# A change to a kernel

A Trainium2 kernel in raw Bass. Each change is traced through the code before it is run; then its result is given, and at the end why.

## The inputs

From the reference program:

~~~python
kernel_name = 'mk_gnn_ffn_d2_gnn_r8_2027c5'
~~~

The reference program's inputs, by name, type and shape:

~~~text
x: float32 [1250, 512]
src: int32 [41250]
dst: int32 [41250]
L0_gnn_wc: float32 [512, 512]
L0_gnn_wn: float32 [512, 512]
L0_gnn_bias: float32 [512]
L0_ffn_ln_g: float32 [512]
L0_ffn_ln_b: float32 [512]
L0_ffn_Wq: float32 [512, 512]
L0_ffn_Wk: float32 [512, 512]
L0_ffn_Wv: float32 [512, 512]
L0_ffn_Wo: float32 [512, 512]
L0_ffn_qn_g: float32 [64]
L0_ffn_kn_g: float32 [64]
L0_ffn_gate_W: float32 [512, 8]
L0_ffn_gate_b: float32 [8]
L0_ffn_W1: float32 [8, 512, 256]
L0_ffn_b1: float32 [8, 256]
L0_ffn_W2: float32 [8, 256, 512]
L0_ffn_b2: float32 [8, 512]
L1_gnn_W_self: float32 [512, 512]
L1_gnn_W_neigh: float32 [512, 512]
L1_gnn_bias: float32 [512]
L1_gnn_gamma: float32 [512]
L1_gnn_beta: float32 [512]
L1_ffn_pos_w: float32 [512, 1, 3]
L1_ffn_pos_b: float32 [512]
L1_ffn_qkv_w: float32 [1536, 512]
L1_ffn_qkv_b: float32 [1536]
L1_ffn_wo_w: float32 [512, 512]
L1_ffn_wo_b: float32 [512]
~~~

## The kernel

This version passes the check below. Parts that the changes do not touch are left out, as marked.

~~~python
from contextlib import ExitStack
import concourse.bass as bass
from concourse import mybir
F32 = mybir.dt.float32
F16 = mybir.dt.float16
F32R = mybir.dt.float32r
I32 = mybir.dt.int32
ALU = mybir.AluOpType
ACT = mybir.ActivationFunctionType
AX_X = mybir.AxisListType.X
P = 128
N = 1250
NT = (N + P - 1) // P
NP = NT * P
TAIL = N - (NT - 1) * P
D = 512
KD = D // P
H = 8
DH = D // H
HP = H // 2
NE = 41250
ET = (NE + P - 1) // P
EG = (ET + P - 1) // P
# ... lines 24 to 43 left out
BANK = 512
# ... lines 45 to 63 left out
def graph_in(nc, m, io, space, wc, own, hi, lo, ahead):
# ... lines 65 to 84 left out
    for t in range(ET):
        for kind, at in (("cols", cols_at), ("own", own_at)):
            if t in at:
                side[kind, at[t]] = len(order)
                order.append((kind, at[t]))
# ... lines 90 to 93 left out
    with ExitStack() as ctx:
        s = Stage(nc, m, ctx, "gi")
        (s_made, s_zeroed, s_blank, s_edges, s_nodes, s_small, s_wc, s_base, s_split, s_flag, s_keyed, s_cols,
         s_lined, s_flagged, s_onehot, s_used, s_closed, s_drained, s_flipped, s_kept, s_shift, s_mean, s_var, s_inv,
# ... lines 98 to 101 left out
        raw = space("raw", 69632, [P, 2, EG, P], I32)
        part = space("part", 72704, [P, 2, EG, P], I32)
        key = space("key", 75776, [P, 4, EG, P])
        ends = space("ends", 81920, [P, 3, EG * P])
# ... lines 106 to 108 left out
        tile_i = space("tile_i", 96992, [P, EG], I32)
        base = space("base", 97024, [P, EG])
        worst = space("worst", 97056, [P, 3])
# ... lines 112 to 117 left out
        ps_f = s.psum("ps_f", [P, 3 * BANK])
        ps_s = s.psum("ps_s", [P, 2, BANK])
        ps_w = ps_s[0:1, 0, :]
# ... lines 121 to 125 left out
        def _(sp):
            sp.wait_ge(s_blank, 2)
            for n, name in enumerate(("src", "dst")):
                e = io[name]
                for g in range(EG):
                    rows = min(P, full - g * P)
                    sp.dma_start(raw[0:rows, n, g, :], e[g * P * P:(g * P + rows) * P].rearrange(
# ... lines 133 to 138 stand in the diff
                sp.dma_start(vec[:, :], io[small].rearrange("(a d) -> a d", a=1).broadcast_to([P, D])
                             ).then_inc(s_small, 16)
            sp.dma_start(m.v_b[:, :], io["L1_ffn_qkv_b"][2 * D:3 * D].rearrange("(a d) -> a d", a=1)
                         .broadcast_to([P, D])).then_inc(s_small, 16)
            for dst, src in ahead[1]:
# ... lines 144 to 147 left out
        def _(pool):
            pool.iota(tile_i[:, :], [[P, EG]], base=0, channel_multiplier=1).then_inc(s_made, 1)
            pool.memset(m.identf[:, :], 0.0).then_inc(s_made, 1)
            pool.wait_ge(s_made, 2)
            pool.affine_select(out=m.identf[:, :], in_=m.identf[:, :], compare_op=ALU.not_equal, fill=1.0,
# ... lines 153 to 166 left out
            pool.tensor_tensor(m.shift[:, :], st[:, 1, :], m.scale[:, :], ALU.mult).then_inc(s_scaled, 1)
# ... lines 168 to 171 left out
        def _(dve):
            dve.memset(raw[:, 0, :, :], AWAY).then_inc(s_blank, 1)
            dve.memset(raw[:, 1, :, :], N - 1).then_inc(s_blank, 1)
            dve.memset(m.X[:, NT - 1, :], 0.0).then_inc(s_zeroed, 1)
            dve.memset(none[:, :], 0.0).then_inc(s_blank, 1)
            dve.wait_ge(s_made, 1)
            dve.tensor_scalar(tile_i[:, :], tile_i[:, :], SLOPE, None, ALU.mult).then_inc(s_base, 1)
# ... lines 179 to 181 left out
            dve.tensor_scalar(base[:, :], tile_i[:, :], float(-REACH), 0.0, ALU.add, ALU.max).then_inc(s_base, 1)
            dve.wait_ge(s_base, 3)
            dve.tensor_scalar(base[:, :], base[:, :], float(N - WIN), None, ALU.min).then_inc(s_base, 1)
            dve.wait_ge(s_made, 4)
            dve.tensor_copy(m.ruler[:, :], ruler_i[:, :]).then_inc(s_base, 1)
            dve.tensor_copy(m.ident16[:, :], m.identf[:, :]).then_inc(s_base, 1)
            dve.wait_ge(s_edges, 16 * 2 * (EG + 1))
            dve.tensor_scalar(part[:, 0, :, :], raw[:, 0, :, :], P - 1, None, ALU.bitwise_and).then_inc(s_split, 1)
            dve.tensor_scalar(part[:, 1, :, :], raw[:, 0, :, :], 7, None, ALU.arith_shift_right).then_inc(s_split, 1)
            dve.wait_ge(s_base, 4)
# ... lines 192 to 208 stand in the diff
            dve.tensor_scalar(flag[:, 1:2], flag[:, 0:1], -1e6, None, ALU.is_gt).then_inc(s_flag, 1)
# ... lines 210 to 216 stand in the diff
            def one_hot(u, b_of, m_of, width):
                dve.tensor_scalar(hot_b[:, u, :], m.ruler[:, 0:P], b_of, None, ALU.is_equal)
                dve.tensor_scalar(hot_m[:, u, 0:width], m.ruler[:, 0:width], m_of, None, ALU.is_equal
                                  ).then_inc(s_onehot, 1)
            def invert():
                dve.wait_ge(s_var, NT + 1)
# ... lines 223 to 228 stand in the diff
                    with dve.Fori(chunks[0], chunks[-1] + 1) as c:
                        with dve.Fori(0, ET) as t:
                            dve.wait_ge(s_used, c * ET + t + 1)
                            one_hot(0, ends[:, 0, bass.ds(t, 1)], ends[:, 2, bass.ds(t, 1)], CW)
                        dve.wait_ge(s_used, c * ET + ET + 1)
                        dve.tensor_scalar(ends[:, 2, :], ends[:, 2, :], float(-CW), None, ALU.add
                                          ).then_inc(s_shift, 1)
                        dve.wait_ge(s_shift, c + 1)
            with dve.Else():
                for t in range(ET):
# ... lines 239 to 242 left out
                    one_hot(t % HOTS, ends[:, 0, t:t + 1], ends[:, 1, t:t + 1], WIN * NT)
        @block.tensor
        def _(pe):
            def flip(j):
                if j:
                    pe.wait_ge(s_kept, j)
                for a in range(NT):
                    mm = pe.matmul(ps_f[:, a * P:(a + 1) * P], m.AT[:, a, j * P:(j + 1) * P], m.ident16[:, :],
                                   start=True, stop=True)
                mm.then_inc(s_flipped, 1)
            def open_side(kind, n):
                v = side[kind, n]
# ... lines 255 to 257 left out
            def turn_rows(t):
                bank = open_side("cols", t)
                pe.wait_ge(s_rows, t + 1)
                for k in range(KD):
                    mm = pe.transpose(bank[:, k * P:(k + 1) * P], xn[:, t % XR, k * P:(k + 1) * P], m.identf[:, :])
# ... lines 263 to 270 left out
                mm.then_inc(s_side, 1)
            def beside(t):
                if t in cols_at:
                    turn_rows(cols_at[t])
# ... lines 275 to 288 stand in the diff
            pe.wait_ge(s_flagged, 1)
# ... lines 290 to 295 stand in the diff
                        pe.wait_ge(s_drained, c - CHUNKS + 1)
                    pe.matmul(bank[:, 0:CW], none[:, :], m.ruler[:, 0:CW], start=True, stop=False)
                    with pe.Fori(0, ET) as t:
                        pe.wait_ge(s_onehot, t + (c * ET + 1))
# ... lines 300 to 331 left out
                    for c0, j in flips_at.get(t, ()):
                        pe.wait_ge(s_drained, c0 + 1)
                        flip(j)
        @block.scalar
# ... lines 336 to 341 stand in the diff
            act.dma_start(m.X[0:TAIL, NT - 1, :], x[(NT - 1) * P:N, :]).then_inc(s_nodes, 16)
            def mean():
                act.wait_ge(s_nodes, 64)
                for t in range(NT):
                    act.activation(hi[:, t, :], m.X[:, t, :], ACT.Copy, accum_out=st[:, 0, t:t + 1]
# ... lines 347 to 349 left out
            def variance(ts):
                act.wait_ge(s_mean, NT + 1)
                for t in ts:
                    act.activation(hi[:, t, :], m.X[:, t, :], ACT.Square, bias=st[:, 1, t:t + 1],
# ... lines 354 to 359 left out
            def normed(t):
# ... lines 361 to 364 left out
                act.activation(xn[:, t % XR, :], m.X[:, t, :], ACT.Identity, bias=m.shift[:, t:t + 1],
                               scale=m.scale[:, t:t + 1]).then_inc(s_rows, 1)
                act.wait_ge(s_rows, t + 1)
                act.copy(hi[:, t, :], xn[:, t % XR, :]).then_inc(s_high, 1)
            def keep_cols(t):
# ... lines 370 to 373 left out
                act.copy(xt[:, t % XT, :, :], ps_s[:, v % 2, :].rearrange("p (k c) -> p k c", k=KD)
                         ).then_inc(s_side_kept, 1)
            def keep_own(t):
                v = side["own", t]
                act.wait_ge(s_side, v + 1)
                act.copy(own[:, t, :], ps_s[:, v % 2, :]).then_inc(s_side_kept, 1)
            def keep_flip(j):
                act.wait_ge(s_flipped, j + 1)
                act.activation(m.A[:, j, :], ps_f[:, 0:NP], ACT.Copy, accum_out=m.deg_d[:, j:j + 1]
                               ).then_inc(s_kept, 1)
            for t in range(ET):
                if t == 10:
                    mean()
                elif t == 22:
# ... lines 388 to 408 left out
def causal_layer(nc, m, io, space, wqkv, gains, QO, KT, V, ahead):
# ... lines 410 to 413 left out
    groups, before = [], [0]
# ... lines 415 to 426 left out
    with ExitStack() as ctx:
# ... lines 428 to 461 left out
        ps_o = banks[:, 7, 0:P]
# ... lines 463 to 467 left out
        def _(sp):
# ... lines 469 to 482 left out
            for half in range(2):
                sp.wait_ge(s_fetched[half], 64 * HP)
# ... lines 485 to 521 left out
        def _(pe):
            def turn_x(t):
                pe.wait_ge(s_rows, t + 1)
                if t:
                    pe.wait_ge(s_cols, t)
# ... lines 527 to 529 left out
            def project(t, n, done):
                pe.wait_ge(s_cols, t + 1)
# ... lines 532 to 565 left out
            def scores(n):
# ... lines 567 to 569 left out
                if h == 0:
                    pe.wait_ge(s_staged_k, 2)
# ... lines 572 to 592 left out
            def weigh(v):
# ... lines 594 to 599 left out
                last = before[pairs[v][1] + 1] - 1
                pe.wait_ge(s_kept_a, kept_upto["act"][last])
                if kept_upto["dve"][last]:
                    pe.wait_ge(s_kept_d, kept_upto["dve"][last])
# ... lines 604 to 620 left out
        def _(act):
# ... lines 622 to 640 left out
            def keep_v(t):
                act.wait_ge(s_v_ps, t + 1)
                act.copy(V[:, t, :], ps_v).then_inc(s_v_kept, 1)
# ... lines 644 to 669 left out
            def keep(n):
                for g, (a, w) in enumerate(groups[n]):
                    q = before[n] + g
                    if kept_by[q] == "act":
                        act.wait_ge(s_turned, q + 1)
                        w = -(-w // P) * P
                        act.copy(turned(n)[:, a:a + w], ps_t(q)[:, 0:w]).then_inc(s_kept_a, 1)
# ... lines 677 to 690 left out
        def _(dve):
            def scale_cols(t):
# ... lines 693 to 698 left out
                ins.then_inc(s_cols, 1)
# ... lines 700 to 716 left out
            dve.tensor_scalar(gains[:, 2 * KD + 1:2 * KD + 2], gains[:, 2 * KD + 1:2 * KD + 2], float(DH) ** 0.5,
                              None, ALU.mult).then_inc(s_gained, 1)
# ... lines 719 to 726 left out
            dve.tensor_copy(kh[:, 0, :], kl[:, 0, :].bitcast(F32)).then_inc(s_staged_k, 1)
            dve.wait_ge(s_staged_k, 1)
            dve.tensor_tensor(kl[:, 0, :], kl[:, 0, :].bitcast(F32), kh[:, 0, :].bitcast(F32), ALU.subtract
                              ).then_inc(s_staged_k, 1)
            def largest(n):
# ... lines 732 to 735 left out
                dve.tensor_tensor(own, own, m.causal[:, 0:w - t * P], ALU.add).then_inc(s_masked, 1)
# ... lines 737 to 770 left out
def experts(nc, m, io, space, QO, wo, gw, gb, b1, b2, s_early, early_done, w1, w2, AT, at_kept, ahead):
# ... lines 772 to 796 left out
    with ExitStack() as ctx:
# ... lines 798 to 907 left out
        def _(act):
            def keep(G, u, to):
                w = GROUPS[G][1]
                act.wait_ge(s_h_ps, u + 1)
                act.copy(to[:, 0:w], h_bank(u)[:, 0:w]).then_inc(s_h_free, 1)
# ... lines 913 to 945 left out
        def _(dve):
            def gates(G):
# ... lines 948 to 958 left out
                dve.tensor_reduce(total, gx[:, 1, 0:nr, :], AX_X, ALU.add).then_inc(s_step, 1)
# ... lines 960 to 962 left out
                dve.tensor_tensor(g[:, t0:t0 + nr, :], gx[:, 1, 0:nr, :], inv.unsqueeze(2).broadcast_to([P, nr, EX]),
                                  ALU.mult).then_inc(s_gate, 1)
# ... lines 965 to 970 left out
            def add(G, e):
                for t in tiles(G):
                    n = rows(t)
                    x_t = m.X[0:n, t, :]
                    v = x_use[e, t]
                    dve.wait_ge(s_x_ps, v + 1)
                    if e == "b2":
                        dve.tensor_tensor(x_t, x_t, x_bank(v)[0:n, :], ALU.add).then_inc(s_x_free, 1)
                    else:
                        dve.wait_ge(s_x_free, v - len(tiles(G)) + 1)
                        dve.scalar_tensor_tensor(out=x_t, in0=x_bank(v)[0:n, :], scalar=g[0:n, t, e:e + 1], in1=x_t,
                                                 op0=ALU.mult, op1=ALU.add).then_inc(s_x_free, 1)
            for G in range(NG):
# ... lines 984 to 986 left out
                add(G, "b2")
                for e in range(EX):
                    add(G, e)
# ... lines 990 to 992 left out
                for t in tiles(G):
                    dve.bn_stats(m.stats[:, t, :], m.X[:, t, :])
def top_layer(nc, m, io, space, raw_qk, raw_v, taps, qb, s_ahead, ahead_done, out):
# ... lines 996 to 1000 left out
    scale = float(D) ** -0.5
    v_groups = [range(0, 4), range(4, 8), range(8, NT)]
    turns = [0, KD, 2 * KD, 1, KD + 1, 2 * KD + 1, 2, KD + 2, 2 * KD + 2, 3, KD + 3, 2 * KD + 3]
    qk_jobs = [[("q", 0)], [("k", 0)], [("q", 1)], [("k", 1)], [("q", 2), ("k", 2)]]
    work_at, kept_after, jobs_before = {}, {}, {}
    for i in range(1, HP):
        for v, job in enumerate(qk_jobs):
# ... lines 1008 to 1015 stand in the diff
        if n in work_at:
            jobs += 1
# ... lines 1018 to 1032 stand in the diff
        QO = space("tl_QO", 0, [P, KD, NP])
        KT = space("tl_KT", 20480, [P, 2, NP])
# ... lines 1035 to 1041 stand in the diff
        qs = space("tl_qs", 86016, [P, 2, NP], F32R)
        kh = space("tl_kh", 96256, [P, 2, NP], F32R)
        kl = space("tl_kl", 106496, [P, 2, NP], F32R)
        qh = space("tl_qh", 116736, [P, NP], F32R)
        ex = space("tl_ex", 121856, [P, EXS, NP])
# ... lines 1047 to 1056 left out
        ps_t, ps_o = banks[:, 6, :], banks[:, 7, :]
# ... lines 1058 to 1062 left out
        def proj_bank(t):
            return banks[:, t % 6, :]
# ... lines 1065 to 1068 left out
        def _(sp):
            sp.wait_ge(s_first_kept, 6)
            for i in range(HP):
                for half in range(2):
                    r = slice(half * DH, (half + 1) * DH)
                    if i:
                        sp.wait_ge(s_job_kept, qk_kept[i])
                        sp.wait_ge(s_scored, (2 * i + half - 1) * NT)
                    for arrived, rows in ((kl, KT[r, i % 2:i % 2 + 1, :]), (qs, QO[r, i:i + 1, :])):
# ... lines 1078 to 1089 stand in the diff
                sp.dma_start(out[t * P:t * P + rows, :], m.X[0:rows, t, :]).then_inc(s_stored, 16)
            sp.wait_ge(s_stored, 16 * NT)
        @block.gpsimd
        def _(pool):
            upper, lower = slice(0, DH), slice(DH, P)
            def stage(hi, step):
# ... lines 1096 to 1102 left out
                elif step == 1:
                    op = pool.tensor_tensor(kl[:, half, :], kl[:, half, :].bitcast(F32),
                                            kh[:, half, :].bitcast(F32), ALU.subtract)
                elif step == 2:
                    op = pool.tensor_copy(qh[lower, :], qs[lower, half, :].bitcast(F32))
                elif step == 3:
# ... lines 1109 to 1114 left out
            def negate(n):
                pool.wait_ge(s_max, n + 1)
                pool.tensor_scalar(negm[:, n:n + 1], m8[:, n % TOPS, 0:1], -1.0, None, ALU.mult).then_inc(s_negm, 1)
# ... lines 1118 to 1124 left out
            def normalise(j):
# ... lines 1126 to 1129 left out
                pool.tensor_tensor(QO[r, i, t * P:(t + 2) * P], ot[r, j % 2, :], spread_to[r, j % 2, :], ALU.mult
                                   ).then_inc(s_normed, 1)
                pool.wait_ge(s_normed, j + 1)
# ... lines 1133 to 1137 left out
            for n in range(TN + 4):
                if n < TN:
                    negate(n)
                if 0 <= n - 1 < TN:
                    subtract(n - 1)
                if n >= 5 and n % 2:
                    normalise((n - 5) // 2)
# ... lines 1145 to 1150 stand in the diff
        @block.tensor
        def _(pe):
            def turn_weight(v):
                b = turns[v]
                raw = raw_v[:, b - 2 * KD, :] if b >= 2 * KD else raw_qk[:, b, :]
                if v >= 2:
                    pe.wait_ge(s_w_kept, v - 1)
                for k in range(KD):
                    mm = pe.transpose(banks[:, v % 2, k * P:(k + 1) * P], raw[:, k * P:(k + 1) * P], m.identf[:, :])
                mm.then_inc(s_w_turned, 1)
            def turn_rows(t):
# ... lines 1162 to 1164 left out
                for k in range(KD):
                    mm = pe.transpose(banks[:, 2 + t % 2, k * P:(k + 1) * P], zn[:, t % 3, k * P:(k + 1) * P],
                                      m.identf[:, :])
# ... lines 1168 to 1188 left out
            for job in qk_jobs:
                for name, c in job:
# ... lines 1191 to 1197 left out
            for v, ts in enumerate(v_groups):
                if v >= 2:
                    pe.wait_ge(s_job_kept, v - 1)
                project_v(banks[:, 7 - v % 2, :], 0, ts).then_inc(s_job, 1)
            def scores(n):
                i, half, t = place(n)
                if n == 0:
                    pe.wait_ge(s_staged_k, 2)
# ... lines 1206 to 1209 left out
                for part in (kh, kl):
                    for a, w in pieces(N):
                        mm = pe.matmul(logits(n)[:, a:a + w], qs[:, half, t * P:(t + 1) * P],
                                       part[:, half, a:a + w], start=(part is kh), stop=(part is kl))
                mm.then_inc(s_scored, 1)
            def spread(j):
# ... lines 1216 to 1218 left out
                for u in range(2):
                    mm = pe.matmul(ps_t[r, (2 + u) * P:(3 + u) * P],
                                   inv[:, 2 * j + u:2 * j + u + 1].broadcast_to([P, DH]), m.identf[:, :],
                                   start=True, stop=True)
                return mm
            def turn(n, g):
                if g == 0:
                    pe.wait_ge(s_probs, n + 1)
                    if n == 0:
                        pe.wait_ge(s_job_kept, len(v_groups))
# ... lines 1229 to 1231 left out
                for b in range(w // P):
                    mm = pe.transpose(ps_t[:, b * P:(b + 1) * P], ex[:, n % EXS, a + b * P:a + (b + 1) * P],
                                      m.identf[:, :])
# ... lines 1235 to 1237 left out
            def weigh(j, ks):
                h = 2 * j // NT
                if ks[0] == 0:
                    pe.wait_ge(s_kept, NG * (2 * j + 2))
                    pe.wait_ge(s_job_kept, kept_after[2 * j + 3])
                    if j:
                        pe.wait_ge(s_drained, 2 * j)
                for k in ks:
                    for u in range(2):
                        mm = pe.matmul(ps_o[u * DH:(u + 1) * DH, 0:P],
# ... lines 1248 to 1250 left out
                if ks[-1] == NT - 1:
                    mm.then_inc(s_weighed, 1)
            def job(n, part):
                kind, i, what = work_at[n]
                if part == 0:
                    if n >= 5:
# ... lines 1257 to 1263 stand in the diff
                    else:
                        name, c = what[part // 2]
                        for k in (2 * (part % 2), 2 * (part % 2) + 1):
                            mm = project_qk(ps_o[:, part // 2 * 256:], i, name, c, k)
                elif kind == "v":
# ... lines 1269 to 1278 stand in the diff
                pe.wait_ge(s_normed, (TN - NT + t) // 2 + 1)
                b = (t // 3) % 2
                pe.wait_ge(s_exp, TN - 1 + b)
# ... lines 1282 to 1289 stand in the diff
            scores(0)
            for n in range(TN + 3):
                back = n - 2
                even = n >= 4 and n % 2 == 0
# ... lines 1294 to 1297 left out
                if n in work_at:
                    job(n, 0)
                if 0 <= back < TN:
                    turn(back, 1)
                if n in work_at:
                    job(n, 1)
# ... lines 1304 to 1307 left out
                if n in work_at:
                    job(n, 2)
                    job(n, 3)
# ... lines 1311 to 1315 left out
                elif n == TN:
                    project(2)
                    project(3)
                elif n == TN + 1:
# ... lines 1320 to 1324 left out
        def _(act):
            def normed(t):
                if t >= 3:
                    act.wait_ge(s_x_turned, t - 2)
                act.activation(zn[:, t % 3, :], m.X[:, t, :], ACT.Identity, bias=m.shift[:, t:t + 1],
                               scale=m.scale[:, t:t + 1]).then_inc(s_zn, 1)
            def keep_rows(t):
                act.wait_ge(s_x_turned, t + 1)
                act.copy(z[:, :, t * P + 1:(t + 1) * P + 1],
# ... lines 1334 to 1343 left out
            def keep_qk(bank, i, name, c, done):
                a, w = cuts[c]
                if name == "q":
                    act.activation(QO[:, i, a:a + w], bank[:, 0:w], ACT.Identity, scale=scale, bias=qb[:, i:i + 1]
# ... lines 1348 to 1351 left out
            def keep_v(bank, i, ts):
                act.copy(V[:, i % 2, ts[0]:ts[-1] + 1, :],
                         bank[:, 0:len(ts) * P].rearrange("p (t c) -> p t c", c=P)).then_inc(s_job_kept, 1)
            def keep_job(n):
                kind, i, what = work_at[n]
                act.wait_ge(s_job, jobs_before[n] + 1)
                if kind == "qk":
                    if i >= 2:
                        for half in range(2):
                            act.wait_ge(s_fetched[half], 64 * (i - 1))
                    for name, c in what:
                        keep_qk(ps_o[:, 256:512] if name == "k" and len(what) == 2 else ps_o, i, name, c, s_job_kept)
                elif kind == "v":
# ... lines 1365 to 1371 stand in the diff
            normed(1)
            for t in range(NT):
                if t + 2 < NT:
                    normed(t + 2)
# ... lines 1376 to 1381 left out
            for job in qk_jobs:
                for name, c in job:
# ... lines 1384 to 1386 left out
            for v, ts in enumerate(v_groups):
                act.wait_ge(s_job, v + 1)
# ... lines 1389 to 1404 left out
            def keep(n, g):
# ... lines 1406 to 1409 left out
                if g == NG - 1 and n % 2:
                    j = n // 2
                    if j >= 2:
                        act.wait_ge(s_normed, j - 1)
                    act.copy(pt[:, n % PTS, a:a + w], ps_t[:, 0:w])
                    i, half, t = place(n)
                    r = slice(half * DH, (half + 1) * DH)
                    act.copy(spread_to[r, j % 2, :], ps_t[r, w:w + 2 * P]).then_inc(s_kept, 1)
                else:
                    act.copy(pt[:, n % PTS, a:a + w], ps_t[:, 0:w]).then_inc(s_kept, 1)
            def drain(j):
# ... lines 1421 to 1423 left out
                if j >= 2:
                    act.wait_ge(s_normed, j - 1)
                for u in range(2):
                    act.copy(ot[r, j % 2, u * P:(u + 1) * P], ps_o[u * DH:(u + 1) * DH, 0:P]).then_inc(s_drained, 1)
# ... lines 1428 to 1446 left out
        def _(dve):
# ... lines 1448 to 1451 left out
            def sides(c):
# ... lines 1453 to 1458 left out
                for v, tap in enumerate((0, 2)):
                    for k in range(KD):
# ... lines 1461 to 1464 left out
                        dve.scalar_tensor_tensor(out=ct[:, k, a:a + w], in0=z[:, k, a + tap:a + tap + w],
                                                 scalar=taps[:, k, tap:tap + 1], in1=ct[:, k, a:a + w],
                                                 op0=ALU.mult, op1=ALU.add).then_inc(s_conv, 1)
            dve.wait_ge(s_ahead, ahead_done)
            dve.memset(z[:, :, 0:1], 0.0).then_inc(s_edge, 1)
            dve.tensor_scalar(qb[:, 0:KD], qb[:, 0:KD], scale, None, ALU.mult)
            dve.tensor_scalar(taps[:, :, 1:2], taps[:, :, 1:2], 1.0, None, ALU.add).then_inc(s_tapped, 1)
# ... lines 1472 to 1477 left out
            dve.tensor_copy(kh[:, 0, :], kl[:, 0, :].bitcast(F32)).then_inc(s_staged_k, 1)
            dve.wait_ge(s_staged_k, 1)
            dve.tensor_tensor(kl[:, 0, :], kl[:, 0, :].bitcast(F32), kh[:, 0, :].bitcast(F32), ALU.subtract
                              ).then_inc(s_staged_k, 1)
# ... lines 1482 to 1499 left out
                largest(n)
                if n >= 2 and n % 2 == 0:
                    invert(n // 2 - 1)
            invert(TN // 2 - 1)
# ... lines 1504 to 1509 stand in the diff
    return [range(0, 4), range(4, 8), range(8, NT)]
def graph_out(nc, m, space, hi, lo, own, wn, s_wn, wn_done, spill):
    CUTS = pieces(NP)
    with ExitStack() as ctx:
        s = Stage(nc, m, ctx, "go")
        (s_spilled, s_summed, s_kept_v, s_kept_a, s_near, s_biased, s_owned, s_sums, s_inv, s_added, s_seen, s_aggr,
         s_root, s_step) = s.signals(
            "spilled summed kept_v kept_a near biased owned sums inv added seen aggr root step")
# ... lines 1518 to 1529 left out
        def _(pool):
            for t in range(NT):
                pool.tensor_tensor(own[:, t, :], own[:, t, :], m.bias0[:, :], ALU.add).then_inc(s_biased, 1)
                pool.wait_ge(s_biased, t + 1)
                pool.tensor_tensor(m.X[:, t, :], m.X[:, t, :], own[:, t, :], ALU.add).then_inc(s_owned, 1)
        @block.tensor
        def _(pe):
            def gather(c):
                a, w = CUTS[c]
                for f in range(KD):
                    if c:
                        pe.wait_ge(s_kept_a if f % 2 else s_kept_v, 2 * (c - 1) + f // 2 + 1)
                    for t in range(NT):
                        for part in (hi, lo):
                            mm = pe.matmul(ps_a[:, f, 0:w], part[:, t, f * P:(f + 1) * P], m.A[:, t, a:a + w],
                                           start=(t == 0 and part is hi), stop=(t == NT - 1 and part is lo))
                    mm.then_inc(s_summed, 1)
            def near(t):
                pe.wait_ge(s_kept_a, 2 * (t // 4) + 2)
                pe.wait_ge(s_kept_v, 2 * (t // 4) + 2)
                if t >= 2:
                    pe.wait_ge(s_added, t - 1)
# ... lines 1552 to 1564 left out
        def _(act):
            def keep(c):
                a, w = CUTS[c]
                for f in (1, 3):
                    act.wait_ge(s_summed, KD * c + f + 1)
                    act.copy(agg[:, f, a:a + w], ps_a[:, f, 0:w]).then_inc(s_kept_a, 1)
# ... lines 1571 to 1583 left out
        def _(dve):
# ... lines 1585 to 1589 left out
            def add(t):
                dve.wait_ge(s_near, t + 1)
                dve.wait_ge(s_owned, t + 1)
                dve.scalar_tensor_tensor(out=m.X[:, t, :], in0=ps_n[:, t % 2, :], scalar=inv[:, t:t + 1],
                                         in1=m.X[:, t, :], op0=ALU.mult, op1=ALU.add).then_inc(s_added, 1)
                dve.wait_ge(s_added, t + 1)
                dve.bn_stats(m.stats[:, t, :], m.X[:, t, :]).then_inc(s_seen, 1)
            def scales(i):
# ... lines 1598 to 1605 left out
                dve.tensor_tensor(tmp[:, 1, a:b], m.mv[:, a:b, 1], m.scale[:, a:b], ALU.mult).then_inc(s_step, 1)
                dve.wait_ge(s_step, 6 * i + 2)
                dve.tensor_tensor(tmp[:, 1, a:b], tmp[:, 1, a:b], m.scale[:, a:b], ALU.mult).then_inc(s_step, 1)
# ... lines 1609 to 1611 left out
                dve.tensor_tensor(m.scale[:, a:b], m.scale[:, a:b], tmp[:, 3, a:b], ALU.mult).then_inc(s_step, 1)
                dve.wait_ge(s_step, 6 * i + 5)
                dve.scalar_tensor_tensor(out=m.shift[:, a:b], in0=m.mv[:, a:b, 0], scalar=-1.0, in1=m.scale[:, a:b],
                                         op0=ALU.mult, op1=ALU.mult).then_inc(s_step, 1)
            for a in range(NT):
                dve.tensor_reduce(m.deg_s[:, a:a + 1], m.AT[:, a, :], AX_X, ALU.add).then_inc(s_sums, 1)
            dve.wait_ge(s_sums, NT)
            dve.tensor_tensor(inv[:, :], m.deg_s[:, :], m.padded[:, :], ALU.add).then_inc(s_inv, 1)
# ... lines 1620 to 1634 left out
def graph_last(nc, m, space, raw_ws, raw_wn, s_weights, weights_done, ahead):
    CUTS = pieces(NP)
    XR, XT = 3, 2
    with ExitStack() as ctx:
# ... lines 1639 to 1670 left out
        def _(pool):
# ... lines 1672 to 1675 left out
            for t in range(NT):
                pool.wait_ge(s_own_kept, t + 1)
                pool.tensor_tensor(own[:, t, :], own[:, t, :], m.bias1[:, :], ALU.add).then_inc(s_biased, 1)
                pool.wait_ge(s_rows, t + 1)
                pool.tensor_tensor(m.X[:, t, :], m.X[:, t, :], m.beta1[:, :], ALU.add).then_inc(s_biased, 1)
        @block.tensor
        def _(pe):
            def turn_rows(t):
                pe.wait_ge(s_rows, t + 1)
                if t >= 2:
                    pe.wait_ge(s_cols, t - 1)
# ... lines 1687 to 1689 left out
            def turn_weight(w):
                raw, _out, b = weights[w]
# ... lines 1692 to 1696 left out
            def own_rows(t):
                if t == 0:
                    pe.wait_ge(s_w_kept, KD)
                pe.wait_ge(s_cols, t + 1)
# ... lines 1701 to 1720 left out
            def near(t):
# ... lines 1722 to 1725 left out
                else:
                    pe.wait_ge(s_added, t - 1)
# ... lines 1728 to 1749 left out
        def _(act):
            def normed(t):
# ... lines 1752 to 1757 left out
                act.copy(hi[:, t, :], xn[:, t % XR, :]).then_inc(s_high, 1)
            def keep_own(t):
                act.wait_ge(s_own, t + 1)
                act.copy(own[:, t, :], ps_n[:, t % 2, :]).then_inc(s_own_kept, 1)
            def keep(c):
                a, w = CUTS[c]
                for f in (1, 3):
                    act.wait_ge(s_summed, KD * c + f + 1)
                    act.copy(agg[:, f, a:a + w], ps_a[:, f, 0:w]).then_inc(s_kept_a, 1)
# ... lines 1767 to 1795 left out
        def _(dve):
# ... lines 1797 to 1804 left out
            def keep_cols(t):
# ... lines 1806 to 1808 left out
                dve.tensor_copy(xt[:, t % XT, :, :], ps_t[:, t % 2, :, :]).then_inc(s_cols, 1)
# ... lines 1810 to 1814 left out
            def moments(t):
# ... lines 1816 to 1819 left out
                dve.scalar_tensor_tensor(out=h[:, t % 3, :], in0=ps_n[:, t % 2, :], scalar=inv[:, t:t + 1],
                                         in1=own[:, t, :], op0=ALU.mult, op1=ALU.add).then_inc(s_added, 1)
                dve.wait_ge(s_added, t + 1)
# ... lines 1823 to 1825 left out
            def affine(t):
                ht = h[:, t % 3, :]
                dve.wait_ge(s_aggr, t + 1)
                dve.scalar_tensor_tensor(out=ht, in0=ht, scalar=mv[:, t, 0:1], in1=m.gamma1[:, :],
                                         op0=ALU.subtract, op1=ALU.mult).then_inc(s_step, 1)
# ... lines 1831 to 1834 left out
                dve.scalar_tensor_tensor(out=m.X[:, t, :], in0=ht, scalar=sc[:, 1, t:t + 1], in1=m.X[:, t, :],
                                         op0=ALU.mult, op1=ALU.add).then_inc(s_done, 1)
                dve.wait_ge(s_done, t + 1)
                dve.bn_stats(m.stats[:, t, :], m.X[:, t, :]).then_inc(s_seen2, 1)
            def scales(i):
# ... lines 1840 to 1846 left out
                dve.scalar_tensor_tensor(out=m.shift[:, a:b], in0=m.mv[:, a:b, 0], scalar=-1.0, in1=m.scale[:, a:b],
                                         op0=ALU.mult, op1=ALU.mult).then_inc(s_step2, 1)
            for t in range(NT):
                dve.bn_aggr(m.mv[:, t, :], m.stats[:, t, :]).then_inc(s_mv, 1)
            dve.tensor_tensor(inv[:, :], m.deg_d[:, :], m.padded[:, :], ALU.add).then_inc(s_inv, 1)
# ... lines 1852 to 1854 left out
            dve.scalar_tensor_tensor(out=m.shift[:, :], in0=m.mv[:, :, 0], scalar=-1.0, in1=m.scale[:, :],
                                     op0=ALU.mult, op1=ALU.mult).then_inc(s_scaled, 1)
# ... lines 1857 to 1886 left out
def rows_of(w):
    return w.rearrange("(k p) n -> p k n", p=P)
# ... lines 1889 to 1894 left out
        self.X = sb("X", [P, NT, D])
        self.identf = sb("identf", [P, P])
# ... lines 1897 to 1908 left out
        self.bias0, self.bias1, self.gamma1, self.beta1, self.wo_b, self.v_b = (
            sb(name, [P, D]) for name in ("bias0", "bias1", "gamma1", "beta1", "wo_b", "v_b"))
def build(nc, io, out):
    with ExitStack() as whole, nc.allow_non_contiguous_dma(reason="vectors of a few hundred elements"):
        m = Memory(nc, whole)
        floor = TOP - nc.sbuf_bytes_remaining
        def space(name, at, shape, dt=F32):
            return nc.alloc_sbuf_tensor_at(name, shape, dt, offset=floor + at)
# ... lines 1917 to 1937 left out
        QO = space("QO", 0, [P, KD, NP])
        KT = space("KT", 20480, [P, KD, NP])
        V = space("V", 40960, [P, NT, D])
        wo = space("wo0", 128000, [P, KD, D])
# ... lines 1942 to 1981 left out
def kernel(**inputs):
# ... lines 1983 to 1986 left out
    arrays, io = {}, {}
    for name in _INS:
        a = np.ascontiguousarray(inputs[name])
        arrays[f"in_{name}"] = a
        io[name] = nc.dram_tensor(f"in_{name}", a.shape, mybir.dt.from_np(a.dtype), kind="ExternalInput").ap()
# ... lines 1992 to 1995 left out
~~~

## The check

Each version is built for the chip and then run in the instruction-level simulator with its race detector on. The run must end, and the outputs must be finite and agree with the reference within bounds. A version can fail by a data race, a semaphore race, a deadlock, NaN or inf, wrong values, a read of memory that it has not written, or a refusal by the build. The simulator fills memory that was never written with NaN and refuses most reads of bytes that still belong to an earlier tile.

## Change 1, to the kernel above

~~~diff
--- before.py
+++ after.py
@@ -133,6 +133,7 @@
                         "(t p) -> t p", p=P)).then_inc(s_edges, 16)
                 sp.dma_start(raw[last_p:last_p + 1, n, last_g, 0:rest], e[full * P:NE].rearrange(
                     "(a p) -> a p", a=1)).then_inc(s_edges, 16)
+            sp.wait_ge(s_edges, 16 * 2 * (EG + 1))
             sp.dma_start(wc[:, :, :], rows_of(io["L0_gnn_wc"])).then_inc(s_wc, 16)
             for vec, small in ((m.bias0, "L0_gnn_bias"), (m.bias1, "L1_gnn_bias"), (m.gamma1, "L1_gnn_gamma"),
                                (m.beta1, "L1_gnn_beta"), (m.wo_b, "L1_ffn_wo_b")):
@@ -192,17 +193,15 @@
             dve.tensor_tensor(key[:, 3, :, :], raw[:, 1, :, :], base[:, :].unsqueeze(2).broadcast_to([P, EG, P]),
                               ALU.subtract).then_inc(s_split, 1)
             dve.wait_ge(s_split, 3)
+            dve.tensor_copy(key[:, 0, :, :], part[:, 0, :, :]).then_inc(s_split, 1)
+            dve.scalar_tensor_tensor(out=key[:, 1, :, :], in0=key[:, 3, :, :], scalar=float(NT), in1=part[:, 1, :, :],
+                                     op0=ALU.mult, op1=ALU.add).then_inc(s_split, 1)
             drel = key[:, 3, :, :].rearrange("p g e -> p (g e)")
             dve.tensor_reduce(worst[:, 0:1], drel, AX_X, ALU.max).then_inc(s_flag, 1)
             dve.tensor_reduce(worst[:, 1:2], drel, AX_X, ALU.min, negate=True).then_inc(s_flag, 1)
             dve.wait_ge(s_flag, 2)
             dve.scalar_tensor_tensor(out=worst[:, 2:3], in0=worst[:, 0:1], scalar=float(1 - WIN), in1=worst[:, 1:2],
                                      op0=ALU.add, op1=ALU.max).then_inc(s_flag, 1)
-            dve.tensor_copy(key[:, 0, :, :], part[:, 0, :, :]).then_inc(s_split, 1)
-            dve.scalar_tensor_tensor(out=key[:, 1, :, :], in0=key[:, 3, :, :], scalar=float(NT), in1=part[:, 1, :, :],
-                                     op0=ALU.mult, op1=ALU.add).then_inc(s_split, 1)
-            dve.scalar_tensor_tensor(out=key[:, 2, :, :], in0=raw[:, 1, :, :], scalar=float(NT), in1=part[:, 1, :, :],
-                                     op0=ALU.mult, op1=ALU.add).then_inc(s_split, 1)
             dve.wait_ge(s_lined, 1)
             dve.tensor_reduce(flag[:, 0:1], ps_w[:, 0:P], AX_X, ALU.max).then_inc(s_flag, 1)
             dve.wait_ge(s_flag, 4)
@@ -210,7 +209,7 @@
             dve.wait_ge(s_flag, 5)
             dve.tensor_copy(flag_i[:, :], flag[:, 1:2]).then_inc(s_flagged, 1)
             dve.wait_ge(s_keyed, 1)
-            dve.tensor_copy(ends[:, :, :].rearrange("p n e -> p (n e)"), ps_f[:, 0:3 * EG * P]).then_inc(s_cols, 1)
+            dve.tensor_copy(ends[:, 0:2, :].rearrange("p n e -> p (n e)"), ps_f[:, 0:2 * EG * P]).then_inc(s_cols, 1)
             dve.wait_ge(s_cols, 1)
             dve.wait_ge(s_flagged, 1)
             dve.wait_ge(s_base, 6)
@@ -223,6 +222,11 @@
                 dve.reciprocal(m.scale[:, :], st[:, 3, :]).then_inc(s_inv, 1)
             scattered = dve.value_load(flag_i[0:1, 0:1], min_val=0, max_val=1)
             with dve.If(scattered):
+                dve.scalar_tensor_tensor(out=key[:, 2, :, :], in0=raw[:, 1, :, :], scalar=float(NT),
+                                         in1=part[:, 1, :, :], op0=ALU.mult, op1=ALU.add).then_inc(s_split, 1)
+                dve.wait_ge(s_keyed, 2)
+                dve.tensor_copy(ends[:, 2, :], ps_f[:, 2 * EG * P:3 * EG * P]).then_inc(s_cols, 1)
+                dve.wait_ge(s_cols, 2)
                 for chunks in (range(0, 3), range(3, NC)):
                     if chunks[0]:
                         invert()
@@ -275,14 +279,14 @@
                 if t in own_at:
                     own_rows(own_at[t])
             pe.wait_ge(s_made, 3)
-            pe.wait_ge(s_flag, 3)
-            pe.transpose(ps_w[:, 0:P], worst[:, 2:3], m.identf[:, :]).then_inc(s_lined, 1)
-            pe.wait_ge(s_split, 6)
-            for n in range(3):
+            pe.wait_ge(s_split, 5)
+            for n in range(2):
                 for g in range(EG):
                     c = (n * EG + g) * P
                     mm = pe.transpose(ps_f[:, c:c + P], key[:, n, g, :], m.identf[:, :])
             mm.then_inc(s_keyed, 1)
+            pe.wait_ge(s_flag, 3)
+            pe.transpose(ps_w[:, 0:P], worst[:, 2:3], m.identf[:, :]).then_inc(s_lined, 1)
             pe.wait_ge(s_cols, 1)
             pe.wait_ge(s_blank, 3)
             pe.wait_ge(s_made, 7)
@@ -290,6 +294,12 @@
             pe.matmul(ps_w[0:1, 0:1], none[:, 0:1], none[:, 0:1], start=True, stop=True).then_inc(s_used, 1)
             scattered = pe.value_load(flag_i[0:1, 0:1], min_val=0, max_val=1)
             with pe.If(scattered):
+                pe.wait_ge(s_split, 6)
+                for g in range(EG):
+                    c = (2 * EG + g) * P
+                    mm = pe.transpose(ps_f[:, c:c + P], key[:, 2, g, :], m.identf[:, :])
+                mm.then_inc(s_keyed, 1)
+                pe.wait_ge(s_cols, 2)
                 for c in range(NC):
                     bank = ps_c[:, c % CHUNKS, :]
                     if c >= CHUNKS:
@@ -336,6 +346,7 @@
         def _(act):
             x = io["x"]
             act.wait_ge(s_zeroed, 1)
+            act.wait_ge(s_edges, 16 * 2 * (EG + 1))
             for a in (0, 3, 6):
                 act.dma_start(m.X[:, a:a + 3, :], x[a * P:(a + 3) * P, :].rearrange("(t p) d -> p t d", p=P)
                               ).then_inc(s_nodes, 16)
@@ -1008,8 +1019,11 @@
             work_at[2 * NT * (i - 1) + 1 + 2 * v] = ("qk", i, job)
         for v, ts in enumerate(v_groups):
             work_at[2 * NT * (i - 1) + 11 + 2 * v] = ("v", i, ts)
+    EARLY = 8
     for b in range(KD):
-        work_at[61 + 2 * b] = ("wo", b, None)
+        work_at[57 + 2 * b] = ("wo", b, None)
+    for t in range(EARLY):
+        work_at[65 + 2 * t] = ("out", t, None)
     evictions, jobs = len(v_groups), len(v_groups)
     for n in range(TN + 4):
         kept_after[n - 1], jobs_before[n] = evictions, jobs
@@ -1018,15 +1032,15 @@
             evictions += len(work_at[n][2]) if work_at[n][0] == "qk" else 1
     qk_kept = [None] + [kept_after[2 * NT * (i - 1) + 1 + 2 * (len(qk_jobs) - 1)] for i in range(1, HP)]
     v_kept = [len(v_groups)] + [kept_after[2 * NT * (i - 1) + 11 + 2 * (len(v_groups) - 1)] for i in range(1, HP)]
-    qkv_jobs = jobs_before[61]
+    qkv_jobs = jobs_before[57]
     with ExitStack() as ctx:
         s = Stage(nc, m, ctx, "tl")
         (s_zn, s_w_turned, s_w_kept, s_x_turned, s_x_kept, s_edge, s_tapped, s_mid, s_conv, s_first, s_first_kept,
-         s_job, s_job_kept, s_wo_in, s_staged_k,
+         s_job, s_job_kept, s_wo_in, s_added, s_staged_k,
          s_fetched_0, s_fetched_1, s_staged, s_scored, s_max, s_negm, s_read, s_max2, s_topped, s_exp, s_rest,
          s_sum, s_inv, s_blank, s_probs, s_turned, s_kept, s_weighed, s_drained, s_normed, s_biased,
          s_projected, s_final, s_stored) = s.signals(
-            "zn w_turned w_kept x_turned x_kept edge tapped mid conv first first_kept job job_kept wo_in staged_k "
+            "zn w_turned w_kept x_turned x_kept edge tapped mid conv first first_kept job job_kept wo_in added staged_k "
             "fetched_0 fetched_1 staged scored max negm read max2 topped exp rest sum inv blank probs turned kept "
             "weighed drained normed biased projected final stored")
         s_fetched = (s_fetched_0, s_fetched_1)
@@ -1035,7 +1049,8 @@
         V = space("tl_V", 30720, [P, 2, NT, P])
         ct = space("tl_ct", 40960, [P, KD, NP])
         wt = space("tl_wt", 61440, [P, KD, 3 * D])
-        raw_wo = space("tl_raw_wo", 40960, [P, KD, D])
+        raw_wo = (m.bias0, m.bias1, m.gamma1, m.beta1)
+        partial = space("tl_partial", 40960, [P, EARLY, D])
         wo = space("tl_wo", 61440, [P, KD, D])
         z = space("tl_z", 96256, [P, KD, NP + 2])
         zn = space("tl_zn", 86016, [P, 3, D])
@@ -1078,12 +1093,12 @@
                         for to in range(2):
                             sp.dma_start(arrived[to * DH:(to + 1) * DH, half:half + 1, :].bitcast(F32), rows
                                          ).then_inc(s_fetched[half], 16)
-                    if (i, half) == (3, 0):
-                        sp.wait_ge(s_job, qkv_jobs)
-                        sp.dma_start(raw_wo[:, :, :], rows_of(io["L1_ffn_wo_w"])).then_inc(s_wo_in, 16)
+                    if (i, half) == (0, 1):
+                        for b in range(KD):
+                            sp.dma_start(raw_wo[b][:, :], io["L1_ffn_wo_w"][b * P:(b + 1) * P, :]).then_inc(s_wo_in, 16)
             for half in range(2):
                 sp.wait_ge(s_fetched[half], 64 * HP)
-            sp.wait_ge(s_wo_in, 16)
+            sp.wait_ge(s_wo_in, 16 * KD)
             for t in range(NT):
                 rows = P if t < NT - 1 else TAIL
                 sp.wait_ge(s_final, t + 1)
@@ -1145,6 +1160,11 @@
                 hi, step = (n + 8) // NT, (n + 8) % NT
                 if 0 < hi < 2 * HP and step < 5:
                     stage(hi, step)
+                if n - 2 in work_at and work_at[n - 2][0] == "out":
+                    t = work_at[n - 2][1]
+                    pool.wait_ge(s_job_kept, kept_after[n - 2])
+                    pool.tensor_tensor(m.X[:, t, :], m.X[:, t, :], partial[:, t, :], ALU.add).then_inc(s_added, 1)
+                    pool.wait_ge(s_added, t + 1)
                 if n < NT:
                     pool.tensor_tensor(m.X[:, n, :], m.X[:, n, :], m.wo_b[:, :], ALU.add).then_inc(s_biased, 1)
                     pool.wait_ge(s_biased, n + 1)
@@ -1257,7 +1277,9 @@
                         pe.wait_ge(s_drained, 2 * ((n - 3) // 2))
                     pe.wait_ge(s_job_kept, kept_after[n - 1])
                     if kind == "wo":
-                        pe.wait_ge(s_wo_in, 16)
+                        pe.wait_ge(s_wo_in, 16 * KD)
+                    if kind == "out":
+                        pe.wait_ge(s_normed, (2 * HP - 3) * NT // 2 + i // 2 + 1)
                 if kind == "qk":
                     if len(what) == 1:
                         mm = project_qk(ps_o, i, what[0][0], what[0][1], part)
@@ -1269,10 +1291,15 @@
                     if part >= len(what):
                         return
                     mm = project_v(ps_o[:, (what[part] - what[0]) * P:], i, what[part:part + 1])
+                elif kind == "wo":
+                    mm = pe.transpose(ps_o[:, part * P:(part + 1) * P], raw_wo[i][:, part * P:(part + 1) * P],
+                                      m.identf[:, :])
                 else:
-                    mm = pe.transpose(ps_o[:, part * P:(part + 1) * P], raw_wo[:, i, part * P:(part + 1) * P],
-                                      m.identf[:, :])
-                last = len(what) - 1 if kind == "v" else KD - 1
+                    if part >= HP - 1:
+                        return
+                    mm = pe.matmul(ps_o, QO[:, part, i * P:(i + 1) * P], wo[:, part, :], start=(part == 0),
+                                   stop=(part == HP - 2))
+                last = len(what) - 1 if kind == "v" else HP - 2 if kind == "out" else KD - 1
                 if part == last:
                     mm.then_inc(s_job, 1)
             def project(t):
@@ -1282,8 +1309,9 @@
                 pe.wait_ge(s_read, TN - 1 + b)
                 if t >= 6:
                     pe.wait_ge(s_final, t - 5)
-                for k in range(KD):
-                    mm = pe.matmul(proj_bank(t), QO[:, k, t * P:(t + 1) * P], wo[:, k, :], start=(k == 0),
+                ks = range(HP - 1, KD) if t < EARLY else range(KD)
+                for k in ks:
+                    mm = pe.matmul(proj_bank(t), QO[:, k, t * P:(t + 1) * P], wo[:, k, :], start=(k == ks[0]),
                                    stop=(k == KD - 1))
                 mm.then_inc(s_projected, 1)
             pe.wait_ge(s_blank, 1)
@@ -1365,7 +1393,10 @@
                     if i >= 2:
                         act.wait_ge(s_weighed, (i - 1) * NT)
                     keep_v(ps_o, i, what)
+                elif kind == "out":
+                    act.copy(partial[:, i, :], ps_o).then_inc(s_job_kept, 1)
                 else:
+                    act.wait_ge(s_job, qkv_jobs)
                     act.copy(wo[:, :, i * P:(i + 1) * P], ps_o.rearrange("p (k c) -> p k c", k=KD)
                              ).then_inc(s_job_kept, 1)
             normed(0)
@@ -1504,6 +1535,8 @@
             for t in range(NT):
                 x_t = m.X[:, t, :]
                 dve.wait_ge(s_biased, t + 1)
+                if t < EARLY:
+                    dve.wait_ge(s_added, t + 1)
                 dve.wait_ge(s_projected, t + 1)
                 dve.tensor_tensor(x_t, x_t, proj_bank(t), ALU.add).then_inc(s_final, 1)
 def scale_groups():
~~~

### Trace

1. Hunks in order.
 - graph_in, sync and scalar queues: each gains a wait `s_edges >= 16*2*(EG+1)` before later loads.
 - graph_in, vector: `key[:,0]` and `key[:,1]` move before the `worst` reductions. `key[:,2]` leaves the common path, and the `ends` copy shrinks to rows 0:2.
 - graph_in, vector and tensor `If`: `key[:,2]`, its transposes and `ends[:,2]` are added, on `s_split` 6, `s_keyed` 2 and `s_cols` 2.
 - graph_in, tensor: the key transposes come before the `ps_w` transpose.
 - top_layer tables: "wo" jobs move to 57..63, eight "out" jobs are added, and `qkv_jobs` is taken at 57.
 - top_layer memory: `raw_wo` becomes four `m` vectors, `partial` appears at 40960, and `s_added` is new.
 - top_layer queues: four sync DMAs; pool adds `partial` to `m.X`; the tensor engine runs the out jobs and a shortened `project`; scalar keeps `partial`; vector waits on `s_added`.

2. Edge waits. EG=3 and each of two names issues 3 row loads plus one remainder, so 8 DMAs give 128 = 16*2*4. Rows for g=0,1,2 are 128, 128 and 66 (`full` = 322), all positive. The loads need only `s_blank` 2, from vector memsets issued first. Could the scalar wait block the edge loads? They sit on sync and need nothing from scalar. All three waiters use the full total, so no partial DMA count is trusted.

3. Vector keys. `s_split` gives part0=1, part1=2 and key3=3, then `dve.wait_ge(s_split, 3)`. Copies key0=4 and key1=5 read only finished bytes. `s_flag` keeps its order: the two reductions reach 2, wait 2, `worst[:,2]` gives 3, the ps_w reduction gives 4, `is_gt` gives 5. The reductions read `key[:,3]`, covered by wait 3.

4. Tensor order. `s_split >= 5` covers key0 and key1. Transposes land at c=0..767 of `ps_f`, banks 0 and 1, each 128 columns inside one bank. `s_keyed` becomes 1. Then `s_flag >= 3` leads to the `ps_w` transpose and `s_lined`. Vector waits `s_lined` first, and neither tensor wait depends on anything after that wait. No cycle. The copy of `ps_f[:, 0:768]` fills `ends[:,0:2]`, 2*384 columns, after `s_keyed` 1.

5. `ends[:,2]` is unwritten on the common path. Who reads it? Only the scattered branch through `ends[:, 2, bass.ds(t,1)]` and the shift. The `Else` branch uses `ends[:,0]` and `ends[:,1]`. Inside the `If`, vector writes key2 (`s_split` 6), tensor waits 6 and transposes to columns 768..1151, in banks 1 and 2. Bank 1 was last read by vector before `s_cols` 1, which tensor awaited. `s_keyed` 2 precedes the copy, and both queues wait `s_cols` 2. Both engines branch on the same flag, so the counts pair up. Whether a left-out tile reuses `raw` or `part` is not printed.

6. Job tables. With HP=4 and NT=10, the printed head arithmetic gives TN=80. The i=3 qk jobs are at 41..49 and the v jobs at 51, 53, 55. The wo jobs are at 57, 59, 61, 63 and the out jobs at 65..79. No key collides. `qkv_jobs` = 3 + 3*8 = 27. A wo job at 57 is kept after `s_job` 28, so its write into `wo` (61440..69632, over `wt`) follows every read of `wt`.

7. `raw_wo` in the four vectors. Printed readers of `m.bias0` are in graph_out, and of `m.bias1`, `m.gamma1`, `m.beta1` in graph_last. Top_layer prints none. By the names (the L1 ffn weights are the last layer) those stages precede it. The call order is left out. Each is [P,512] and receives rows b*128..b*128+127, the same bytes `rows_of` gave. `s_wo_in` totals 64, and both waiters use 16*KD=64. The Trainium skill's DMA page says only the full count shows that data landed when DMAs share a semaphore, and the full sum is what is awaited.

8. `partial`: 8*512*4 = 16384 bytes, 40960..57344, inside `ct` (ends 61440). `ct` is last read by the v jobs at 51, 53 and 55. The scalar write for job 65 waits on `s_job` at a count that includes them. The convolution writes to `ct` were consumed by those matmuls. Closed by the `s_job` wait in `keep_job`.

9. Out job at n=65, i=0. Waits: `s_drained` 2*((65-3)//2)=62, pairs 0..30, the last weigh being issued at n=64. `s_job_kept` kept_after[64] includes all four wo evictions. `s_normed` 5*10//2+0+1=26 covers heads 0..5 for tile pair 0. Parts 0, 1, 2 read `QO[:,part,0:128]`, whose two heads each belong to heads 0..5. Middle, i=4: 28. Last, i=7 at n=79: drained 76, normed 29, j=28, produced in pool iteration 61. All are available.

10. Accumulation in bank 7. Could another `start` in that bank clear the written bits between parts? The PSUM page says a first matmul clears the whole bank in its quadrants. `weigh` runs from even n by the `even` variable, and multi-part qk jobs already depend on odd n being clear; `turn` and `spread` write bank 6. After out job 65, `weigh(31)` waits kept_after[65]; after 79, `weigh(38)` waits kept_after[79]. Part 3 returns early and `last`=2 carries the increment exactly once.

11. Pool addition. At n=67 it waits kept_after[65], whose dictionary entry includes the job at 65; the last is n=81 for job 79, inside range(84). Could it deadlock? Pool has already passed negate(67), subtract(66) and normalise(31). Negate(67) requires scores 67, and tensor job 65 needs drains up to 30, the evictions in kept_after[64] and older normalisations. Scalar's exact placement of keep_job is left out, but nothing printed makes it need later pool work. At n=81, normalise(38) precedes the wait, and normalise(39) at 83 follows it; job 79 needs only 29.

12. X ordering. The bias add for tile t is waited on through `s_biased` long before. `s_added` reaches t+1 in order 1..8 and pool waits on each. Vector waits biased, added for t<8, and projected before writing X. GpSimd operands `m.X` and `partial` are both SBUF, and scalar performs the PSUM read.

13. `project`. For t<8, ks=range(3,4): start and stop are both true on k=3, and `partial` holds k=0..2. For t=8,9 all four k remain. The sum is complete once, with no doubling. `wo` is ready by the waits of job 79 and of earlier jobs. The names in `signals` match the tuple, with `added` after `wo_in`.

14. The counts all agree and every moved read has a producer. The riskiest new access is pool's read of `partial` into `m.X`, closed by `pool.wait_ge(s_job_kept, kept_after[n - 2])` and vector's `s_added` wait. The remaining doubt is left-out placement: scalar's loop and tiles near `raw`. The forecast is a pass.

Verdict before the run: it passes the check (chance of passing: 85 in 100).

### Result

The version passed the check.

## Why change 1 passed

A near version failed with a data race:

~~~text
RaceCondition: Single-core race (core 0)
READ(part_60) without proper synchronization with prior op WRITE(part_60) which is DVE instruction #11, but this READ is only synchronized with DVE instructions through #8.
Prior Instruction I-168 : DVE TensorScalarPtr wait:S[gi1_edges]>=128 out=[dt.int32@part_60_set:[[768, 128], [1, 384]]] in=[dt.int32@raw_59_set:[[768, 128], [1, 384]], 127] op0=AluOpType.bitwise_and reverse0=False op1=AluOpType.bypass reverse1=False apply_transpose=False is_tensor_scalar_addr=False is_scalar_tensor_tensor=False is_tensor_tensor_scan=False negate_second_output=False  update:S[gi1_split]++1
[cut]
~~~

From that version to this one:

~~~diff
--- before.py
+++ after.py
@@ -193,6 +193,6 @@
             dve.tensor_tensor(key[:, 3, :, :], raw[:, 1, :, :], base[:, :].unsqueeze(2).broadcast_to([P, EG, P]),
                               ALU.subtract).then_inc(s_split, 1)
+            dve.wait_ge(s_split, 3)
             dve.tensor_copy(key[:, 0, :, :], part[:, 0, :, :]).then_inc(s_split, 1)
-            dve.wait_ge(s_split, 3)
             dve.scalar_tensor_tensor(out=key[:, 1, :, :], in0=key[:, 3, :, :], scalar=float(NT), in1=part[:, 1, :, :],
                                      op0=ALU.mult, op1=ALU.add).then_inc(s_split, 1)
~~~

The easiest place to break is the moved copy of `key[:, 0, :, :]`. It reads `part[:, 0, :, :]`, written by the `bitwise_and` on the same Vector queue. In this version `dve.wait_ge(s_split, 3)` stands before it, so both `part` writes (1, 2) and `key[:, 3]` (3) have completed.

The near version issues the copy before that wait. Its last earlier wait is `dve.wait_ge(s_base, 4)`. Counting Vector instructions from 1, with one in left-out lines inferred from the `s_base` count, the `base` minimum is #8 and the `bitwise_and` is #11. The message reads exactly so: `WRITE(part_60)` is #11, the READ is synchronized "only" through #8. The printed part of the message does not name the reader; the moved copy is the only printed read of `part[:, 0, :, :]`, and the only access whose order against the wait differs.

The deciding rule comes from the message: queue order does not count as completion on the Vector engine. The Trainium skill's VectorE page agrees that the DRAIN does not make a same-engine read-after-write safe. It also says one intervening Vector operation removed the measured staleness; here two stand between, so harm from the near version on a chip is not shown (not run).

The late `partial` path is kept by `pool.wait_ge(s_job_kept, kept_after[n - 2])` and by Vector's `s_added` wait.

The trace in hindsight. The forecast was right. Step 3 decided the place that the near version breaks: it quoted `dve.wait_ge(s_split, 3)` and counted part0=1, part1=2, key3=3 before the copies. It did not single out that the copy needs the wait although writer and reader share one queue. Steps 9 to 13 closed the `partial` path. Recounted: 27 jobs before 57, `s_normed` 26, 28 and 29, drains 62 and 76, pool iteration 81 within 84. Step 7 rested on a call order guessed from names, step 5 on unseen reuse of `raw` and `part`, steps 6, 9, 10 and 11 partly on left-out loop placement, and step 8 on left-out reads of `ct` (the v projections are not printed either), though its `s_job` wait covers all 27 jobs. The pass settles these doubts for the simulator.

To carry over. When a Vector instruction is moved up next to a semaphore wait, check that the wait covering the producers of every operand still precedes it, even where the producer is on the same queue.
